# Linear-attention normalisation split over ScalarE, GpSimd and VectorE for the first five token groups, with the sign moved into the block mask

A Trainium2 kernel in raw Bass, reviewed for correctness before it was run.

## The reference

~~~python
import numpy as np
import jax
import jax.numpy as jnp
def _softmax(x, axis=-1):
    return jax.nn.softmax(x, axis=axis)
def _gelu(x):
    return jax.nn.gelu(x, approximate=True)
def _silu(x):
    return jax.nn.silu(x)
def _sigmoid(x):
    return jax.nn.sigmoid(x)
def _layernorm(x, axis=-1, eps=1e-05):
    m = jnp.mean(x, axis=axis, keepdims=True)
    v = jnp.var(x, axis=axis, keepdims=True)
    return (x - m) / jnp.sqrt(v + eps)
def _scatter_add(tgt, idx, src, axis=0):
    return tgt.at[idx].add(src)
def _segment_sum(src, seg, n):
    return jax.ops.segment_sum(src, seg, n)
kernel_name = 'mk_seq_postln_d1_jaxref_r8_e687d2'
def setup_inputs(seed: int=0):
    np.random.seed(seed)
    _w = jnp.asarray
    def _L0_attn_setup():
        import jax, jax.numpy as jnp
        import numpy as np
        DIM = 128
        HEADS = 16
        HEAD_DIM = DIM // HEADS
        FEAT = 32
        B, N = (4, 512)
        def _elu1(x):
            return jnp.where(x > 0, x + 1.0, jnp.exp(x))
        key = jax.random.key(seed)
        k_x, k_qkv, k_proj, k_wo, k_bo = jax.random.split(key, 5)
        x = jax.random.normal(k_x, (B, N, DIM), dtype=jnp.float32)
        w_qkv = jax.random.normal(k_qkv, (DIM, 3 * DIM), dtype=jnp.float32) * (1.0 / np.sqrt(DIM))
        proj_matrix = jax.random.normal(k_proj, (HEADS, HEAD_DIM, FEAT), dtype=jnp.float32) * (1.0 / np.sqrt(HEAD_DIM))
        w_out = jax.random.normal(k_wo, (DIM, DIM), dtype=jnp.float32) * (1.0 / np.sqrt(DIM))
        b_out = jax.random.normal(k_bo, (DIM,), dtype=jnp.float32) * 0.01
        return {'x': x, 'w_qkv': w_qkv, 'proj_matrix': proj_matrix, 'w_out': w_out, 'b_out': b_out}
    _L0_attn_in = _L0_attn_setup()
    def _L0_ffn_setup():
        import jax, jax.numpy as jnp
        import numpy as np
        B, S, H, F, E = (4, 256, 128, 512, 8)
        key = jax.random.key(seed)
        ks = jax.random.split(key, 8)
        s = 1.0 / np.sqrt(H)
        sf = 1.0 / np.sqrt(F)
        return {'x': jax.random.normal(ks[0], (B, S, H), jnp.float32), 'wr': jax.random.uniform(ks[1], (H, E), jnp.float32, -s, s), 'br': jax.random.uniform(ks[2], (E,), jnp.float32, -s, s), 'w1': jax.random.uniform(ks[3], (E, H, F), jnp.float32, -s, s), 'b1': jax.random.uniform(ks[4], (E, F), jnp.float32, -s, s), 'w2': jax.random.uniform(ks[5], (E, F, H), jnp.float32, -sf, sf), 'b2': jax.random.uniform(ks[6], (E, H), jnp.float32, -sf, sf)}
    _L0_ffn_in = _L0_ffn_setup()
    _d = {'L0_attn_x': _L0_attn_in['x'], 'L0_attn_w_qkv': _L0_attn_in['w_qkv'], 'L0_attn_proj_matrix': _L0_attn_in['proj_matrix'], 'L0_attn_w_out': _L0_attn_in['w_out'], 'L0_attn_b_out': _L0_attn_in['b_out'], 'L0_ffn_wr': _L0_ffn_in['wr'], 'L0_ffn_br': _L0_ffn_in['br'], 'L0_ffn_w1': _L0_ffn_in['w1'], 'L0_ffn_b1': _L0_ffn_in['b1'], 'L0_ffn_w2': _L0_ffn_in['w2'], 'L0_ffn_b2': _L0_ffn_in['b2']}
    _x0 = _d['L0_attn_x']
    _d['L0_attn_x'] = jax.random.normal(jax.random.fold_in(jax.random.key(seed), 1), (4, 1024, 128), dtype=_x0.dtype)
    del _x0
    return _d
def reference(L0_attn_x, L0_attn_w_qkv, L0_attn_proj_matrix, L0_attn_w_out, L0_attn_b_out, L0_ffn_wr, L0_ffn_br, L0_ffn_w1, L0_ffn_b1, L0_ffn_w2, L0_ffn_b2):
    def _L0_attn_ref(x, w_qkv, proj_matrix, w_out, b_out):
        import jax, jax.numpy as jnp
        import numpy as np
        DIM = 128
        HEADS = 16
        HEAD_DIM = DIM // HEADS
        FEAT = 32
        B, N = (4, 512)
        def _elu1(x):
            return jnp.where(x > 0, x + 1.0, jnp.exp(x))
        b, n, d = x.shape
        h, hd = (HEADS, HEAD_DIM)
        qkv = x @ w_qkv
        q, k, v = jnp.split(qkv, 3, axis=-1)
        to_heads = lambda t: t.reshape(b, n, h, hd).transpose(0, 2, 1, 3)
        q, k, v = (to_heads(q), to_heads(k), to_heads(v))
        q_proj = _elu1(jnp.einsum('bhnd,hdf->bhnf', q, proj_matrix))
        k_proj = _elu1(jnp.einsum('bhnd,hdf->bhnf', k, proj_matrix))
        kv = jnp.einsum('bhnf,bhnd->bhfd', k_proj, v)
        attn = jnp.einsum('bhnf,bhfd->bhnd', q_proj, kv)
        k_sum = k_proj.sum(axis=2)
        z = 1.0 / (jnp.einsum('bhnf,bhf->bhn', q_proj, k_sum) + 1e-08)
        attn = attn * z[..., None]
        out = attn.transpose(0, 2, 1, 3).reshape(b, n, d)
        return out @ w_out + b_out
    def _L0_ffn_ref(x, wr, br, w1, b1, w2, b2):
        import jax, jax.numpy as jnp
        import numpy as np
        B, S, H, F, E = (4, 256, 128, 512, 8)
        scores = jnp.einsum('bsh,he->bse', x, wr) + br
        expert_id = jnp.argmax(scores, axis=-1)
        h = jnp.einsum('bsh,ehf->ebsf', x, w1) + b1[:, None, None, :]
        h = jax.nn.gelu(h, approximate=False)
        y = jnp.einsum('ebsf,efh->ebsh', h, w2) + b2[:, None, None, :]
        one_hot = jax.nn.one_hot(expert_id, E, dtype=x.dtype)
        out = jnp.einsum('ebsh,bse->bsh', y, one_hot)
        return out
    x = L0_attn_x
    x = _layernorm(x + _L0_attn_ref(x, L0_attn_w_qkv, L0_attn_proj_matrix, L0_attn_w_out, L0_attn_b_out), axis=-1)
    x = _layernorm(x + _L0_ffn_ref(x, L0_ffn_wr, L0_ffn_br, L0_ffn_w1, L0_ffn_b1, L0_ffn_w2, L0_ffn_b2), axis=-1)
    return x
_drawn_inputs = setup_inputs
def setup_inputs(seed=0):
    import zlib
    import numpy as np
    out = dict(_drawn_inputs(seed))
    spreads = {}
    factors = {'L0_ffn_b1': 3.144}
    for name, (base, spread) in spreads.items():
        noise = np.random.default_rng([zlib.crc32(name.encode()), seed]).standard_normal(out[name].shape)
        drawn = base * np.exp(spread * noise) if base else spread * noise
        out[name] = jnp.asarray(drawn.astype(out[name].dtype))
    for name, factor in factors.items():
        out[name] = (out[name] * factor).astype(out[name].dtype)
    return out
~~~

## The kernel before

This version passed the check below.

Parts that the change does not touch are left out, as marked.

~~~python
from contextlib import ExitStack
import concourse.bass as bass
from concourse import mybir
F32 = mybir.dt.float32
F32R = mybir.dt.float32r
BF16 = mybir.dt.bfloat16
I32 = mybir.dt.int32
ALU = mybir.AluOpType
ACT = mybir.ActivationFunctionType
AX = mybir.AxisListType
ENG = mybir.EngineType
P = 128
LN_EPS = 1e-5
DEN_EPS = 1e-8
def build(nc, x, w_qkv, proj, w_out, b_out, wr, br, w1, b1, w2, b2, out):
    B, N, D = x.shape
    H, HD, F = proj.shape
    E, _, FF = w1.shape
    T = B * N // P
    TB = N // P
    GT = 4
    G = T // GT
    NF = H * F
    C = NF // P
    HC = H // C
    CD = HC * HD
    FC = FF // P
    NT = T + E - 1
    CAP = B * N + P
    RW = D + 4
    NO_TOKEN = 1 << 20
# ... lines 32 to 35 left out
    sorted_rows = nc.dram_tensor("sorted_rows", [E * CAP, RW], F32, kind="Internal").ap()
    ctx = ExitStack()
    with ctx:
        def sb(name, shape, dt=F32):
            return ctx.enter_context(nc.sbuf_tensor(name, shape, dt))
        def sem(name):
            return ctx.enter_context(nc.semaphore(name))
        pair = [ctx.enter_context(nc.psum_tensor(f"pair{i}", [P, 1024], F32)) for i in range(3)]
        bank = [pair[i // 2][:, (i % 2) * 512:(i % 2 + 1) * 512] for i in range(6)]
        bank += [ctx.enter_context(nc.psum_tensor(f"bank{i}", [P, 512], F32)) for i in range(6, 8)]
# ... lines 46 to 59 left out
        bout_score = sb("bout_score", [P, E])
        block_mask = sb("block_mask", [P, 2 * D])
        ones_kv = sb("ones_kv", [P, CD])
        den_eps = sb("den_eps", [P, 1])
        zero = sb("zero", [P, 1])
        minus_one = sb("minus_one", [P, 1])
        share = sb("share", [P, 1], BF16)
        wout_sb = sb("wout_sb", [P, D + E])
        bout_sb = sb("bout_sb", [P, D])
        wr_sb = sb("wr_sb", [P, E])
        br_sb = sb("br_sb", [P, E])
        WB = 6
        w1_slot = sb("w1_slot", [P, WB, FF])
        WX = FF + D + FC
        w2_sb = sb("w2_sb", [P, E * WX])
        w2_parts = w2_sb[:, :].rearrange("p (e x) -> p e x", e=E)
        b1_rows = sb("b1_rows", [E * FC, P])
        minus_half = sb("minus_half", [P, 6])
        apart = sb("apart", [P, 408])
        region = sb("region", [P, E])
        region_up = sb("region_up", [P, E])
        x_all = sb("x_all", [P, T, D])
        xT_all = sb("xT_all", [P, 2, T * P], F32R)
        KB = 4
        kfeat = sb("kfeat", [P, KB, NF])
        VB = 2 * GT
        ksum = sb("ksum", [P, 2, NF])
        vals = sb("vals", [P, VB, D + E])
        x_score = sb("x_score", [P, T, E])
        kvT = sb("kvT", [P, 2 * D])
        kv_diag = sb("kv_diag", [P, B * 2 * D])
        QB = 4
        XR = 4
        qexp = sb("qexp", [P, QB, 512])
        qfeat = sb("qfeat", [P, 2, C, 512])
        den_inv = sb("den_inv", [P, 2, 512])
        newton = sb("newton", [P, 512])
        attnT = sb("attnT", [P, 2, GT * P])
        res = sb("res", [P, 2, GT, D])
        stats = sb("stats", [P, GT, 6])
# ... lines 100 to 138 left out
        PR = 8
        PC = 3
        NPF = E * CAP // (P * PR * PC)
        assert NPF * P * PR * PC == E * CAP
        pad_rows = sb("pad_rows", [P, PR, RW])
        XS = 13
# ... lines 145 to 205 left out
        kvT_turned = sem("kvT_turned")
        kv_kept = sem("kv_kept")
        xb_done = sem("xb_done")
        q_pre = sem("q_pre")
        q_exp = sem("q_exp")
        q_done = sem("q_done")
        den_pre = sem("den_pre")
        attn_pre = sem("attn_pre")
        log_ready = sem("log_ready")
        inv_ready = sem("inv_ready")
        newton_ready = sem("newton_ready")
        rden_ready = sem("rden_ready")
        attnT_ready = sem("attnT_ready")
        out_pre = sem("out_pre")
        res_ready = sem("res_ready")
        stats_ready = sem("stats_ready")
        mv_ready = sem("mv_ready")
        ve_ready = sem("ve_ready")
        rstd_ready = sem("rstd_ready")
        shift_ready = sem("shift_ready")
        number_ready = sem("number_ready")
        x1_ready = sem("x1_ready")
        mid_ready = sem("mid_ready")
        scaled_ready = sem("scaled_ready")
        score_ready = sem("score_ready")
# ... lines 231 to 261 left out
        TAB_E, TAB_A, TAB_B, TAB_C = 8, 14, 33, 49
# ... lines 263 to 279 left out
        HALF = NF // 2
        UT, UB = T // 2, TB // 2
        def pair_sums(u):
            return u - (u + 1) // UB if u > 0 else 0
        def summed(u):
            return u % UB < UB - 1
# ... lines 286 to 288 left out
        kvT_part = [pair[i][:, HALF:512] for i in range(3)]
        kv_bank, xT_bank = bank[6], bank[7]
        def kvT_pair(b):
            return ((b + 1) * TB + 4) % 3 if b < B - 1 else 2
        kexp = qexp
        hT = qfeat[:, 0, 2:4, :]
        q_bank = [bank[7], bank[0], bank[1], bank[2]]
        num_bank, den_bank = bank[3], bank[6]
        o_tiles = pair[2][:, :].rearrange("p (a f) -> p a f", a=2)[:, :, 0:2 * (D + E)].rearrange("p a (i f) -> p a i f", i=2)
        def rank_slots(g):
            return bank[5 if g < G - 3 else 7][:, 384:384 + (GT + 1) * E]
        xs_bank, h_bank, y_bank = bank[0], [bank[1], bank[2]], [bank[3], bank[6], bank[4], bank[5]]
        GA, GB = 4, 6
        NA, NB = [-((E * (P - 1) - g * GT * P) // P) for g in (GA, GB)]
        assert NA < XS < NB < NT and (NT - XS) * RW <= T * D and (NB - XS) * RW <= 2 * GT * D
        BATCHES = [range(0, 6), range(29, 32), range(32, 34), range(34, 37)]
        ROOTS = [range(t, t + 4) for t in range(6, 26, 4)] + [range(26, 29)]
        ROOT_OF = {t: n for n, tiles in enumerate(ROOTS) for t in tiles}
        ROOT_STEPS = 12
        ROOT_FROM = {tiles[-1] + 1 + i: (n, 4 * i) for n, tiles in enumerate(ROOTS) for i in range(ROOT_STEPS // 4)}
        ALONE = BATCHES[-1][-1] + 1
        assert ALONE == NT - 2
        LAST_OF = {tiles[-1]: j for j, tiles in enumerate(BATCHES)}
        BATCH_OF = {t: j for j, tiles in enumerate(BATCHES) for t in tiles}
        LAST_ROWS = len(BATCHES[-1])
        MOST_ROWS = max(len(tiles) for tiles in BATCHES)
        NORMALISED_IN = {s: (s - 6,) for s in range(6, 28)}
        NORMALISED_IN |= {28: (22, 23), 29: (24,), 30: (25,), 31: (26,), 32: (27, 28), 33: (29, 30), 34: (31,), 35: (32, 33)}
        POWER_BEFORE = {27: 1, 30: 2, 34: 3}
        assert MOST_ROWS <= 6
        assert sorted(t for tiles in NORMALISED_IN.values() for t in tiles) == list(range(ALONE - LAST_ROWS))
        assert all(BATCHES[BATCH_OF[t]][-1] <= s if t in BATCH_OF else ROOTS[ROOT_OF[t]][-1] + 3 <= s
                   for s, tiles in NORMALISED_IN.items() for t in tiles)
        def row_slot(t):
# ... lines 323 to 391 left out
        def _(pool):
            g_ = nc.gpsimd
            g_.memset(ones_bf[:, :], 1.0)
            g_.memset(share[:, :], 1.0 / P).then_inc(ones_ready, 1)
            g_.memset(ident[:, :], 1.0).then_inc(zeroed, 1)
            g_.memset(head_mask[:, :], 1.0).then_inc(zeroed, 1)
            g_.memset(mean_of[:, :], 1.0 / D)
            g_.memset(zero[:, :], 0.0)
            g_.memset(minus_one[:, :], -1.0)
            g_.memset(den_eps[:, :], DEN_EPS)
            g_.memset(ln_eps[:, :], LN_EPS)
            pool.wait_ge(zeroed, 2)
            g_.affine_select(out=ident[:, :], in_=ident[:, :], compare_op=ALU.is_equal, fill=0.0, base=0,
                             pattern=[[-1, P]], channel_multiplier=1).then_inc(ident_ready, 1)
            g_.affine_select(out=head_mask[:, :], in_=head_mask[:, :], compare_op=ALU.is_ge, fill=0.0, base=0,
                             pattern=[[-HD, H]], channel_multiplier=1).then_inc(zeroed, 1)
            g_.memset(block_mask[:, :], 1.0).then_inc(zeroed, 1)
            g_.memset(before[:, :], 1.0).then_inc(zeroed, 1)
            pool.wait_ge(zeroed, 3)
            g_.affine_select(out=head_mask[:, :], in_=head_mask[:, :], compare_op=ALU.is_ge, fill=0.0, base=HD - 1,
                             pattern=[[HD, H]], channel_multiplier=-1).then_inc(mask_ready, 1)
            g_.memset(ones_kv[:, :], 1.0)
            g_.memset(onehot[:, :, :], 0.0)
            g_.memset(minus_half[:, :], -0.5)
            g_.memset(same_tile[:, :, :], 1.0).then_inc(zeroed, 1)
            g_.memset(ones_e[:, :], 1.0)
            g_.memset(tiles_end[:, :], 0.0)
            g_.memset(second_end[:, :], float(NA))
            pool.wait_ge(zeroed, 6)
            g_.memset(same_tile[:, :, 0:1], 0.0)
            g_.affine_select(out=before[:, :], in_=before[:, :], compare_op=ALU.is_gt, fill=0.0, base=0,
                             pattern=[[1, P]], channel_multiplier=-1)
            g_.affine_select(out=block_mask[:, :], in_=block_mask[:, :], compare_op=ALU.is_ge, fill=0.0, base=0,
                             pattern=[[0, 2 * C], [-F, HC], [0, HD]], channel_multiplier=1).then_inc(zeroed, 1)
            pool.wait_ge(zeroed, 7)
            g_.affine_select(out=block_mask[:, :], in_=block_mask[:, :], compare_op=ALU.is_ge, fill=0.0, base=F - 1,
                             pattern=[[0, 2 * C], [F, HC], [0, HD]], channel_multiplier=-1)
            g_.iota(region[:, :], pattern=[[CAP, E]], base=0, channel_multiplier=0, allow_small_or_imprecise_dtypes=True)
            g_.iota(next_row[:, :], pattern=[[CAP, E]], base=0, channel_multiplier=0, allow_small_or_imprecise_dtypes=True)
            g_.iota(tile_no[:, :], pattern=[[1, NT]], base=0, channel_multiplier=0, allow_small_or_imprecise_dtypes=True)
            g_.iota(region_up[:, :], pattern=[[CAP, E]], base=1 - P, channel_multiplier=0,
                    allow_small_or_imprecise_dtypes=True).then_inc(pool_consts, 1)
            g_.memset(pad_rows[:, :, :], 0.0).then_inc(zeroed, 1)
            pool.wait_ge(zeroed, 8)
            g_.iota(pad_rows[:, :, D:D + 1].bitcast(I32), pattern=[[0, PR], [0, 1]], base=NO_TOKEN, channel_multiplier=0).then_inc(pads_ready, 1)
            g_.memset(x1[:, :, :, :], 0.0).then_inc(zeroed, 1)
            def residual_base(g):
                tiles = slice(g * GT, (g + 1) * GT)
                pool.wait_ge(x_turned, (g + 1) * GT)
                g_.tensor_tensor(x_all[:, tiles, :], x_all[:, tiles, :],
                                 bout_sb[:, :].unsqueeze(1).to_broadcast([P, GT, D]), ALU.add).then_inc(xb_done, 1)
            def score_base(g):
                tiles = slice(g * GT, (g + 1) * GT)
                at = g * GT % VB
                pool.wait_ge(v_ready, (g + 1) * GT)
                pool.wait_ge(wout_ready, 2)
                g_.tensor_tensor(x_score[:, tiles, :], vals[:, at:at + GT, D:D + E],
                                 bout_score[:, :].unsqueeze(1).to_broadcast([P, GT, E]), ALU.add).then_inc(xw_ready, 1)
            def inverse_deviation(g):
                par = g % 2
                pool.wait_ge(ve_ready, g + 1)
                reach(pool, x1_ready, GT * (g - 1))
                g_.tensor_tensor(rstd[:, par, :], var_eps[:, par, :], minus_half[:, 0:GT], ALU.pow).then_inc(rstd_ready, 1)
            def token_numbers(g):
                ring = g % XR
                if g == 0:
                    pool.wait_ge(zeroed, 9)
                if g >= XR:
                    pool.wait_ge(scattered[ring], 16 * GT * (g // XR))
                g_.iota(x1[:, ring, :, D:D + 1].bitcast(I32), pattern=[[P, GT], [0, 1]], base=g * GT * P,
                        channel_multiplier=1).then_inc(number_ready, 1)
            def scatter(g, tiles):
                ring = g % XR
                pool.wait_ge(dest_ready, g + 1)
                pool.wait_ge(number_ready, g + 1)
                if g == 0:
                    pool.wait_ge(prefilled, 16 * NPF)
                for i in tiles:
                    pool.wait_ge(x1_ready, GT * g + i + 1)
                    g_.indirect_dma_start(out=sorted_rows, out_offset=bass.IndirectOffsetOnAxis(ap=dest[:, ring, i:i + 1], axis=0),
                                          in_=x1[:, ring, i, :], in_offset=None).then_inc(scattered[ring], 16)
                    if g >= G - 3 and (i < GT - 1 or g == G - 1):
                        keep_apart()
            def group_step(s):
                if 0 <= s - 4 < G:
                    scatter(s - 4, range(GT))
                if 0 <= s - 2 < G:
                    inverse_deviation(s - 2)
                    token_numbers(s - 2)
            last_token = pool.to_reg(B * N - 1)
            def inverse_deviations(j):
                at = slice(BATCHES[j][0], BATCHES[j][-1] + 1)
                pool.wait_ge(ve3_ready, j + 1)
                g_.tensor_tensor(rstd3[:, at], ve3[:, at], minus_half[:, 0:len(BATCHES[j])], ALU.pow).then_inc(rstd3_ready, 1)
            kept = [0]
            def keep_apart():
                reach(pool, apart_set, kept[0])
                g_.memset(apart[:, :], 0.0).then_inc(apart_set, 1)
                kept[0] += 1
            def store(t):
                pool.wait_ge(y_ready, t + 1)
                g_.indirect_dma_start(out=out_rows, out_offset=bass.IndirectOffsetOnAxis(ap=row_slot(t)[:, D:D + 1].bitcast(I32), axis=0),
                                      in_=row_slot(t)[:, 0:D], in_offset=None, bounds_check=last_token,
# ... lines 495 to 497 left out
            def pair_sum(u):
                n = pair_sums(u)
                pool.wait_ge(k_done, 2 * u + 2)
                reach(pool, ksum_added, n - 1)
                at = 2 * u % KB
                g_.tensor_tensor(ksum[:, n % 2, :], kfeat[:, at, :], kfeat[:, at + 1, :], ALU.add).then_inc(ksum_ready, 1)
            for u in range(UT):
                if summed(u):
                    pair_sum(u)
                if u % 2:
                    score_base(u // 2)
            pool.wait_ge(const_in, 16 * 2)
            for g in range(G):
                residual_base(g)
# ... lines 512 to 531 left out
        def _(pe):
# ... lines 533 to 588 left out
            def turn_kv(b):
                pe.wait_ge(kvT_kept, b + 1)
                pe.wait_ge(k_done, min((b + 1) * TB + 2, T))
                for a in range(2):
                    last = nc.tensor.transpose(kvT_part[kvT_pair(b)][:, a * P:(a + 1) * P], kvT[:, a * P:(a + 1) * P], ident[:, :])
# ... lines 594 to 600 left out
            def score_weights():
# ... lines 602 to 604 left out
                mm(bank[4][:, P + E:P + 2 * E], bout_col[:, :].to_broadcast([P, P]), wr_mid[:, :], start=True, stop=True).then_inc(wout_pre, 1)
            def q_chunk(g, k):
                n = g * C + k
                reach(pe, q_done, n - QB + 1)
# ... lines 609 to 617 left out
            for u in range(UT + 3):
# ... lines 619 to 629 left out
                if 0 <= u - 1 < UT:
# ... lines 631 to 635 left out
                    if u == UT:
                        q_chunk(0, 1)
                    add_kv(2 * u - 1)
            def attend_half(g, a, out, done):
                b = g * GT // TB
                for k in range(C):
                    heads = slice(k * CD, (k + 1) * CD)
                    at = (b * 2 + a) * D + k * CD
                    last = mm(out[heads, :], kv_diag[:, at:at + CD], qfeat[:, g % 2, k, :], start=True, stop=True, skip_group_check=True)
                last.then_inc(done, 1)
            def denominators(g):
                pe.wait_ge(q_done, C * (g + 1))
                pe.wait_ge(kv_kept, B)
                reach(pe, newton_ready, g)
                attend_half(g, 1, den_bank, den_pre)
            def numerators(g):
                reach(pe, attnT_ready, g)
                attend_half(g, 0, num_bank, attn_pre)
            def stay_awake(n, out):
                for _ in range(n):
                    mm(out, ones_bf[:, :], share[:, :].to_broadcast([P, 512]), start=True, stop=True)
            def project(g):
                pe.wait_ge(attnT_ready, g + 1)
                reach(pe, res_ready, g)
                reach(pe, mid_ready, g)
                for i in range(GT):
                    last = mm(o_tiles[:, i // 2, i % 2, :], attnT[:, g % 2, i * P:(i + 1) * P], wout_sb[:, :],
                              start=True, stop=True)
                last.then_inc(out_pre, 1)
# ... lines 665 to 668 left out
                if g < G - 3:
                    pe.wait_ge(mid_ready, g + 2)
                mm(rank_slots(g), before[:, :], onehot[:, :, :].rearrange("p i e -> p (i e)"), start=True, stop=False)
                for i in range(GT):
                    last = mm(rank_slots(g)[:, (i + 1) * E:(GT + 1) * E], ones_bf[:, :],
                              onehot[:, i:i + 1, :].to_broadcast([P, GT - i, E]), start=False, stop=(i == GT - 1))
                last.then_inc(rank_pre, 1)
            def group_step(s):
                if 0 < s < G:
                    q_chunk(s, 0)
                    q_chunk(s, 1)
                    q_chunk(s, 2)
                if 0 <= s - 2 < G:
                    project(s - 2)
                if 0 <= s - 1 < G:
                    denominators(s - 1)
                    numerators(s - 1)
                if s < G:
                    q_chunk(s, 3)
                if 0 <= s - 3 < G:
                    ranks(s - 3)
            w_at = {}
            def weights_of(t):
                w_at[t] = offset(pe, ENG.PE, w_tab, t, (E - 1) * WX)
                if t == 0:
                    pe.wait_ge(ffn_in, 16 * (FC + 1))
            def turn(t):
                pe.wait_ge(xs_loaded[t % XS], 16 * (t // XS + 1))
                reach(pe, xsT_ready, t)
                nc.tensor.transpose(xs_bank[:, 0:P], row_slot(t)[:, 0:D], ident[:, :]).then_inc(xs_turned, 1)
# ... lines 699 to 706 left out
            def down(t):
                if t == 0:
                    pe.wait_ge(attnT_ready, G)
                if t == 2:
                    pe.wait_ge(res_ready, G)
# ... lines 712 to 763 left out
        def _(act):
            a_ = nc.scalar
            a_.preload_act_table_set("natural_log_exp_and_others")
            act.wait_ge(w_turned, 2)
            a_.copy(wT[:, :, :].rearrange("p a b -> p (a b)"), bank[0][:, 0:2 * P]).then_inc(w_turn_kept, 1)
            act.wait_ge(ident_ready, 1)
            a_.copy(wkv_part[:, 0, NF:NF + D], wqkv_sb[:, 2 * D:3 * D]).then_inc(w_high, 1)
            def high_weights(part, of):
                a_.copy(part[:, 0, 0:NF], of).then_inc(w_high, 1)
            act.wait_ge(w_feat_pre, 1)
            high_weights(wkv_part, bank[2][:, :])
            def keep_xT(g):
                act.wait_ge(x_turned, (g + 1) * GT)
                a_.copy(xT_all[:, 0, g * 512:(g + 1) * 512], xT_bank[:, :]).then_inc(xT_high, 1)
            def exp_keys(t):
                act.wait_ge(kv_pre, t + 1)
                reach(act, k_done, t - 2)
                e = kexp[:, t % 3, :].rearrange("p (a f) -> p a f", a=2)
                if t % 2:
                    a_.activation(e, keys[t % 3], ACT.Relu, bias=zero[:, :], scale=-1.0).then_inc(k_neg, 1)
                    act.wait_ge(k_neg, t // 2 + 1)
                    a_.activation(kexp[:, t % 3, :], kexp[:, t % 3, :], ACT.Exp, bias=zero[:, :], scale=-1.0).then_inc(k_exp, 1)
                else:
                    a_.activation(e, keys[t % 3], ACT.Exp).then_inc(k_exp, 1)
            def keep_values(t):
                if t >= VB:
                    act.wait_ge(kv_added, t - VB + 1)
                    act.wait_ge(xw_ready, (t - VB) // GT + 1)
                a_.copy(vals[:, t % VB, :], values[t % 3]).then_inc(v_ready, 1)
            def keep_kvT(b):
                act.wait_ge(kv_added, (b + 1) * TB)
                reach(act, kvT_turned, b)
                a_.copy(kvT[:, :], kv_bank[:, 0:2 * P]).then_inc(kvT_kept, 1)
            def exp_q(g, k):
                n = g * C + k
                act.wait_ge(q_pre, n + 1)
                reach(act, q_done, n - QB + 1)
                if n in (0, 2, 3):
                    act.wait_ge(k_done, (T - 2, 0, T - 1, T)[n])
                a_.activation(qexp[:, (n + 2) % QB, :], q_bank[n % QB][:, :], ACT.Exp, bias=minus_one[:, :]).then_inc(q_exp, 1)
            keep_xT(0)
            act.wait_ge(w_feat_pre, 2)
            high_weights(wq_part, bank[5][:, :])
            act.wait_ge(wout_turned, 1)
            a_.copy(woutT[:, :], bank[4][:, 0:P]).then_inc(woutT_ready, 1)
            for u in range(UT + 2):
                if u == UT + 1:
                    exp_q(0, 0)
                    exp_q(0, 1)
                if u > UB and u % UB == 1:
                    keep_kvT(u // UB - 1)
                if 0 <= u < UT:
                    for t in (2 * u, 2 * u + 1):
                        exp_keys(t)
                        keep_values(t)
                if u % 2 == 0 and u // 2 + 1 < G:
                    keep_xT(u // 2 + 1)
            def inverse(g):
                act.wait_ge(den_pre, g + 1)
                reach(act, rden_ready, g - 1)
                a_.activation(den_inv[:, g % 2, :], den_bank[:, :], ACT.Ln, bias=den_eps[:, :]).then_inc(log_ready, 1)
                act.wait_ge(log_ready, g + 1)
                a_.activation(den_inv[:, g % 2, :], den_inv[:, g % 2, :], ACT.Exp, bias=zero[:, :], scale=-1.0).then_inc(inv_ready, 1)
            def layer_norm(g, tiles=range(GT)):
                par = g % 2
                act.wait_ge(shift_ready, g + 1)
                act.wait_ge(number_ready, g + 1)
                for i in tiles:
                    a_.activation(x1[:, g % XR, i, 0:D], res[:, par, i, :], ACT.Identity,
                                  bias=shift[:, par, i:i + 1], scale=rstd[:, par, i:i + 1]).then_inc(x1_ready, 1)
            def group_step(s):
                if 0 < s < G:
                    exp_q(s, 0)
                    exp_q(s, 1)
                if s < G:
                    exp_q(s, 2)
                if 0 <= s - 3 < G:
                    layer_norm(s - 3)
                if 0 <= s - 1 < G:
                    inverse(s - 1)
                if s < G:
                    exp_q(s, 3)
            w_at = {}
            def keep_rows(t):
                act.wait_ge(xs_turned, t + 1)
                reach(act, hid_pre, t - 1)
                a_.copy(xsT[:, t % 2, :], xs_bank[:, 0:P]).then_inc(xsT_ready, 1)
                w_at[t] = offset(act, ENG.Activation, w_tab, t, (E - 1) * WX)
            def gelu(t):
                if t == 0:
                    act.wait_ge(b1_ready, 1)
                    act.wait_ge(attn_pre, G)
                reach(act, y_pre, t - 1)
                act.wait_ge(hid_pre, t + 1)
                for k in range(FC):
                    a_.activation(hT[:, t % 2, k * P:(k + 1) * P], h_bank[t % 2][:, k * P:(k + 1) * P], ACT.Gelu,
                                  bias=w2_sb[:, bass.ds(w_at[t] + (FF + D + k), 1)]).then_inc(hT_ready, 1)
            def tile_step(s):
# ... lines 862 to 887 left out
            def inverse_deviation(n, tiles):
                at = slice(tiles[0] - ALONE, tiles[-1] + 1 - ALONE)
                act.wait_ge(mv3_ready, tiles[-1] + 1)
                a_.activation(log3[:, at], mv3[:, tiles[0]:tiles[-1] + 1, 1], ACT.Ln, bias=ln_eps[:, :]).then_inc(log3_ready, 1)
                act.wait_ge(log3_ready, n + 1)
                a_.activation(inv3[:, at], log3[:, at], ACT.Exp, bias=zero[:, :], scale=-0.5).then_inc(inv3_ready, 1)
            inverse_deviation(0, (NT - 2,))
            inverse_deviation(1, (NT - 1,))
        @block.vector
        def _(dve):
# ... lines 898 to 903 left out
            v.tensor_tensor(wkv_part[:, 1, NF:NF + D], wqkv_sb[:, 2 * D:3 * D], wkv_part[:, 0, NF:NF + D].bitcast(F32),
                            ALU.subtract).then_inc(w_low, 1)
            def low_weights(part, of):
                v.tensor_tensor(part[:, 1, 0:NF], of, part[:, 0, 0:NF].bitcast(F32), ALU.subtract).then_inc(w_low, 1)
            dve.wait_ge(w_high, 2)
            low_weights(wkv_part, bank[2][:, :])
            dve.wait_ge(wr_mean, 1)
            v.tensor_tensor(wr_mid[:, :], wr_sb[:, :], bank[3][:, 0:E], ALU.subtract).then_inc(wr_mid_ready, 1)
            dve.wait_ge(wr_mid_ready, 1)
            v.tensor_copy(wkv_part[:, 0, NF + D:NF + D + E], wr_mid[:, :]).then_inc(wr_high, 1)
            dve.wait_ge(wr_high, 1)
            v.tensor_tensor(wkv_part[:, 1, NF + D:NF + D + E], wr_mid[:, :], wkv_part[:, 0, NF + D:NF + D + E].bitcast(F32),
                            ALU.subtract).then_inc(wr_low, 1)
            def low_part(g):
                cols = slice(g * 512, (g + 1) * 512)
                dve.wait_ge(xT_high, g + 1)
                v.tensor_tensor(xT_all[:, 1, cols], xT_bank[:, :], xT_all[:, 0, cols].bitcast(F32),
                                ALU.subtract).then_inc(xT_low, 1)
            def features(t):
                e, f, k = [a.rearrange("p (a f) -> p a f", a=2) if a is not keys[t % 3] else a
                           for a in (kexp[:, t % 3, :], kfeat[:, t % KB, :], keys[t % 3])]
                dve.wait_ge(k_exp, t + 1)
                if t % 2 == 0:
                    v.tensor_scalar(kexp[:, t % 3, :], kexp[:, t % 3, :], 1.0, None, ALU.min).then_inc(k_min, 1)
                    dve.wait_ge(k_min, t // 2 + 1)
                if t > TB and t % TB == 4:
# ... lines 930 to 958 left out
            def q_features(g, k):
                n = g * C + k
                dve.wait_ge(q_exp, n + 1)
                reach(dve, attn_pre, g - 1)
                v.scalar_tensor_tensor(qfeat[:, g % 2, k, :], q_bank[n % QB][:, :], 1.0, qexp[:, (n + 2) % QB, :],
                                       ALU.max, ALU.min).then_inc(q_done, 1)
            q_features(0, 0)
            q_features(0, 1)
            keep_kv(B - 1)
            def newton_first(g):
                dve.wait_ge(inv_ready, g + 1)
                v.scalar_tensor_tensor(newton[:, :], den_bank[:, :], DEN_EPS, den_inv[:, g % 2, :],
                                       ALU.add, ALU.mult).then_inc(newton_ready, 1)
            def newton_second(g):
                dve.wait_ge(newton_ready, g + 1)
                v.scalar_tensor_tensor(newton[:, :], newton[:, :], 2.0, den_inv[:, g % 2, :],
                                       ALU.subtract, ALU.mult).then_inc(rden_ready, 1)
            def normalise(g):
                dve.wait_ge(rden_ready, g + 1)
                dve.wait_ge(attn_pre, g + 1)
                reach(dve, out_pre, g - 1)
                v.scalar_tensor_tensor(attnT[:, g % 2, :], num_bank[:, :], -1.0, newton[:, :],
                                       ALU.mult, ALU.mult).then_inc(attnT_ready, 1)
            def add_x(g):
                dve.wait_ge(out_pre, g + 1)
                dve.wait_ge(xb_done, g + 1)
                reach(dve, x1_ready, GT * (g - 1))
                v.tensor_tensor(res[:, g % 2, :, :].rearrange("p (a i) d -> p a i d", a=2), o_tiles[:, :, :, 0:D],
                                x_all[:, g * GT:(g + 1) * GT, :].rearrange("p (a i) d -> p a i d", a=2), ALU.add).then_inc(res_ready, 1)
            def add_x_score(g):
                dve.wait_ge(xw_ready, g + 1)
                v.tensor_tensor(mid_score[:, g % 2, :, :].rearrange("p (a i) d -> p a i d", a=2), o_tiles[:, :, :, D:D + E],
                                x_score[:, g * GT:(g + 1) * GT, :].rearrange("p (a i) d -> p a i d", a=2),
                                ALU.add).then_inc(mid_ready, 1)
            def statistics(g, i):
# ... lines 994 to 1047 left out
                ring = g % XR
                dve.wait_ge(pick_ready, g + 1)
                if g >= XR:
                    dve.wait_ge(scattered[ring], 16 * GT * (g // XR))
                with nc.allow_low_precision(reason="row numbers are exact integers"):
                    v.tensor_reduce(dest[:, ring, :], row_pick[:, :, :], AX.X, ALU.add).then_inc(dest_ready, 1)
            def group_step(s):
                attn, route = 0 <= s - 2 < G, 0 <= s - 3 < G
                if attn:
                    newton_first(s - 2)
                if s > 3:
                    rows(s - 4)
                if attn:
                    newton_second(s - 2)
                if route:
                    scale_scores(s - 3)
                if attn:
                    normalise(s - 2)
                if route:
                    shift_of(s - 3)
                if s:
                    q_features(s - 1, 3)
                if route:
                    bias_scores(s - 3)
                if s:
                    q_features(s, 0)
                if route:
                    best_score(s - 3)
                if s:
                    q_features(s, 1)
                if route:
                    is_best(s - 3)
                q_features(s, 2)
                if route:
                    count_best(s - 3)
                if attn:
                    add_x(s - 2)
                if route:
                    choose(s - 3)
                if attn:
                    add_x_score(s - 2)
                    for i in range(GT):
# ... lines 1090 to 1105 left out
            def used_rows(start):
                tab().tensor_tensor(used_i[:, :], next_row[0:1, :], start[0:1, :], ALU.subtract).then_inc(tab_step, 1)
            def used_tiles():
                tab().tensor_scalar(tiles_i[:, :], used_i[:, :], P.bit_length() - 1, None, ALU.arith_shift_right).then_inc(tab_step, 1)
# ... lines 1110 to 1168 left out
            def normalise_tile(t):
# ... lines 1170 to 1172 left out
                else:
                    dve.wait_ge(rstd3_ready, BATCH_OF[t] + 1)
                v.tensor_scalar(row, row, mv3[:, t, 0:1], rstd3[:, t:t + 1], ALU.subtract, ALU.mult).then_inc(y_ready, 1)
            def normalise_tiles(s):
                for t in NORMALISED_IN.get(s, ()):
# ... lines 1178 to 1215 left out
            q_features(7, 0)
            tab().tensor_scalar(tiles_end[:, :], tiles_end[:, :], float(NA), None, ALU.min).then_inc(tab_step, 1)
            best_score(4)
            q_features(7, 1)
# ... lines 1220 to 1226 left out
            add_x(5)
            tab().tensor_tensor(first_tiles[:, :], tiles_end[:, 1:E + 1], tiles_end[:, 0:E], ALU.subtract).then_inc(tab_step, 1)
            choose(4)
            add_x_score(5)
# ... lines 1231 to 1285 left out
            bias_scores(6)
            tab().tensor_tensor(left[:, :], tiles_f[:, :], first_tiles[:, :], ALU.subtract).then_inc(tab_step, 1)
            add_x(7)
            best_score(6)
            add_x_score(7)
            tab().tensor_tensor_scan(second_end[:, 1:E + 1], ones_e[:, :], left[:, :], float(NA), ALU.mult, ALU.add).then_inc(tab_step, 1)
            statistics(7, 0)
            tab().tensor_scalar(second_end[:, :], second_end[:, :], float(NB), None, ALU.min).then_inc(tab_step, 1)
            is_best(6)
            statistics(7, 1)
            ends_passed(second_end, second, NB - NA)
            count_best(6)
            statistics(7, 2)
            tab().tensor_tensor(second_tiles[:, :], second_end[:, 1:E + 1], second_end[:, 0:E], ALU.subtract).then_inc(tab_step, 1)
            choose(6)
            statistics(7, 3)
            tab().tensor_tensor(both_tiles[:, :], first_tiles[:, :], second_tiles[:, :], ALU.add).then_inc(tab_step, 1)
            moments(7, 0)
            moments(7, 1)
            tab().tensor_tensor(kept[:, :], both_tiles[:, 0:E - 1], first_tiles[:, 1:E], ALU.subtract).then_inc(tab_step, 1)
            moments(7, 2)
            moments(7, 3)
# ... lines 1308 to 1371 left out
            normalise_tiles(6)
            tab().tensor_tensor(left[:, :], tiles_f[:, :], both_tiles[:, :], ALU.subtract).then_inc(tab_step, 1)
            weights_of(8)
            add_row(7)
            tab().tensor_tensor_scan(tiles_end[:, 1:E + 1], ones_e[:, :], left[:, :], float(NB), ALU.mult, ALU.add).then_inc(tab_step, 1)
            add_bias(8)
            tab().tensor_tensor(kept[:, :], tiles_f[:, 0:E - 1], both_tiles[:, 1:E], ALU.subtract).then_inc(tab_step, 1)
            row_statistics(7)
            tab().tensor_scalar(jump[:, :], kept[:, :], -float(P), float(CAP), ALU.mult, ALU.add).then_inc(tab_step, 1)
# ... lines 1381 to 1417 left out
            def normalise_alone(t, n):
                row = row_slot(t)[:, 0:D]
                dve.wait_ge(root_step, 3 * n + 3)
                v.tensor_scalar(row, row, mv3[:, t, 0:1], rstd3[:, t:t + 1], ALU.subtract, ALU.mult).then_inc(y_ready, 1)
            last = BATCHES[-1]
            add_row(NT - 2)
# ... lines 1424 to 1441 left out
_INS = ['L0_attn_x', 'L0_attn_w_qkv', 'L0_attn_proj_matrix', 'L0_attn_w_out', 'L0_attn_b_out', 'L0_ffn_wr',
        'L0_ffn_br', 'L0_ffn_w1', 'L0_ffn_b1', 'L0_ffn_w2', 'L0_ffn_b2']
_OUTS = [((4, 1024, 128), 'float32')]
def kernel(**inputs):
# ... lines 1446 to 1451 left out
    for name in _INS:
        a = _np.ascontiguousarray(inputs[name])
        arrays[f"in_{name}_dram"] = a
        args.append(nc.dram_tensor(f"in_{name}_dram", a.shape, _mybir.dt.from_np(a.dtype), kind="ExternalInput").ap())
    for i, (shape, dtype) in enumerate(_OUTS):
        dt = _mybir.dt.from_np(_np.dtype(dtype))
        args.append(nc.dram_tensor(f"out_{i}_dram", shape, dt, kind="ExternalOutput").ap())
# ... lines 1459 to 1463 left out
~~~

## The change

The change takes work off VectorE in the steady part of the attention loop. For groups 0 to 4, ScalarE copies the numerators out of PSUM into `num_sb`, GpSimd multiplies them by the approximate inverse `den_inv`, and VectorE applies the Newton factor `(newton - 2)` in a single pass, so `newton_second` leaves `group_step`. The minus sign is folded into the numerator half of `block_mask`, and the last three groups keep the old two-pass form with factor 1.0. Copying the numerators early also frees their PSUM bank sooner, and PE issues `q_chunk(s, 3)` ahead of `project` to fill the wait.

~~~diff
--- before.py
+++ after.py
@@ -74,8 +74,9 @@
         w2_sb = sb("w2_sb", [P, E * WX])
         w2_parts = w2_sb[:, :].rearrange("p (e x) -> p e x", e=E)
         b1_rows = sb("b1_rows", [E * FC, P])
         minus_half = sb("minus_half", [P, 6])
+        num_sb = sb("num_sb", [P, 512])
         apart = sb("apart", [P, 408])
         region = sb("region", [P, E])
         region_up = sb("region_up", [P, E])
         x_all = sb("x_all", [P, T, D])
@@ -214,8 +215,9 @@
         log_ready = sem("log_ready")
         inv_ready = sem("inv_ready")
         newton_ready = sem("newton_ready")
         rden_ready = sem("rden_ready")
+        num_kept = sem("num_kept")
         attnT_ready = sem("attnT_ready")
         out_pre = sem("out_pre")
         res_ready = sem("res_ready")
         stats_ready = sem("stats_ready")
@@ -297,8 +299,9 @@
         o_tiles = pair[2][:, :].rearrange("p (a f) -> p a f", a=2)[:, :, 0:2 * (D + E)].rearrange("p a (i f) -> p a i f", i=2)
         def rank_slots(g):
             return bank[5 if g < G - 3 else 7][:, 384:384 + (GT + 1) * E]
         xs_bank, h_bank, y_bank = bank[0], [bank[1], bank[2]], [bank[3], bank[6], bank[4], bank[5]]
+        POOL_GROUPS = G - 3
         GA, GB = 4, 6
         NA, NB = [-((E * (P - 1) - g * GT * P) // P) for g in (GA, GB)]
         assert NA < XS < NB < NT and (NT - XS) * RW <= T * D and (NB - XS) * RW <= 2 * GT * D
         BATCHES = [range(0, 6), range(29, 32), range(32, 34), range(34, 37)]
@@ -404,9 +407,10 @@
             g_.affine_select(out=ident[:, :], in_=ident[:, :], compare_op=ALU.is_equal, fill=0.0, base=0,
                              pattern=[[-1, P]], channel_multiplier=1).then_inc(ident_ready, 1)
             g_.affine_select(out=head_mask[:, :], in_=head_mask[:, :], compare_op=ALU.is_ge, fill=0.0, base=0,
                              pattern=[[-HD, H]], channel_multiplier=1).then_inc(zeroed, 1)
-            g_.memset(block_mask[:, :], 1.0).then_inc(zeroed, 1)
+            g_.memset(block_mask[:, 0:D], -1.0)
+            g_.memset(block_mask[:, D:2 * D], 1.0).then_inc(zeroed, 1)
             g_.memset(before[:, :], 1.0).then_inc(zeroed, 1)
             pool.wait_ge(zeroed, 3)
             g_.affine_select(out=head_mask[:, :], in_=head_mask[:, :], compare_op=ALU.is_ge, fill=0.0, base=HD - 1,
                              pattern=[[HD, H]], channel_multiplier=-1).then_inc(mask_ready, 1)
@@ -451,8 +455,12 @@
                 par = g % 2
                 pool.wait_ge(ve_ready, g + 1)
                 reach(pool, x1_ready, GT * (g - 1))
                 g_.tensor_tensor(rstd[:, par, :], var_eps[:, par, :], minus_half[:, 0:GT], ALU.pow).then_inc(rstd_ready, 1)
+            def numerators_times_inverse(g):
+                pool.wait_ge(inv_ready, g + 1)
+                pool.wait_ge(num_kept, g + 1)
+                g_.tensor_tensor(num_sb[:, :], num_sb[:, :], den_inv[:, g % 2, :], ALU.mult).then_inc(rden_ready, 1)
             def token_numbers(g):
                 ring = g % XR
                 if g == 0:
                     pool.wait_ge(zeroed, 9)
@@ -472,8 +480,10 @@
                                           in_=x1[:, ring, i, :], in_offset=None).then_inc(scattered[ring], 16)
                     if g >= G - 3 and (i < GT - 1 or g == G - 1):
                         keep_apart()
             def group_step(s):
+                if 0 <= s - 2 < POOL_GROUPS:
+                    numerators_times_inverse(s - 2)
                 if 0 <= s - 4 < G:
                     scatter(s - 4, range(GT))
                 if 0 <= s - 2 < G:
                     inverse_deviation(s - 2)
@@ -648,9 +658,11 @@
                 pe.wait_ge(kv_kept, B)
                 reach(pe, newton_ready, g)
                 attend_half(g, 1, den_bank, den_pre)
             def numerators(g):
-                reach(pe, attnT_ready, g)
+                if g > POOL_GROUPS:
+                    pe.wait_ge(attnT_ready, g)
+                reach(pe, num_kept, min(g, POOL_GROUPS))
                 attend_half(g, 0, num_bank, attn_pre)
             def stay_awake(n, out):
                 for _ in range(n):
                     mm(out, ones_bf[:, :], share[:, :].to_broadcast([P, 512]), start=True, stop=True)
@@ -677,14 +689,16 @@
                 if 0 < s < G:
                     q_chunk(s, 0)
                     q_chunk(s, 1)
                     q_chunk(s, 2)
+                if 0 <= s - 2 < POOL_GROUPS:
+                    q_chunk(s, 3)
                 if 0 <= s - 2 < G:
                     project(s - 2)
                 if 0 <= s - 1 < G:
                     denominators(s - 1)
                     numerators(s - 1)
-                if s < G:
+                if s < G and not 0 <= s - 2 < POOL_GROUPS:
                     q_chunk(s, 3)
                 if 0 <= s - 3 < G:
                     ranks(s - 3)
             w_at = {}
@@ -820,11 +834,16 @@
                     keep_xT(u // 2 + 1)
             def inverse(g):
                 act.wait_ge(den_pre, g + 1)
                 reach(act, rden_ready, g - 1)
+                reach(act, newton_ready, g - 1)
                 a_.activation(den_inv[:, g % 2, :], den_bank[:, :], ACT.Ln, bias=den_eps[:, :]).then_inc(log_ready, 1)
                 act.wait_ge(log_ready, g + 1)
                 a_.activation(den_inv[:, g % 2, :], den_inv[:, g % 2, :], ACT.Exp, bias=zero[:, :], scale=-1.0).then_inc(inv_ready, 1)
+            def keep_numerators(g):
+                act.wait_ge(attn_pre, g + 1)
+                reach(act, attnT_ready, g)
+                a_.copy(num_sb[:, :], num_bank[:, :]).then_inc(num_kept, 1)
             def layer_norm(g, tiles=range(GT)):
                 par = g % 2
                 act.wait_ge(shift_ready, g + 1)
                 act.wait_ge(number_ready, g + 1)
@@ -840,8 +859,10 @@
                 if 0 <= s - 3 < G:
                     layer_norm(s - 3)
                 if 0 <= s - 1 < G:
                     inverse(s - 1)
+                if 0 <= s - 1 < POOL_GROUPS:
+                    keep_numerators(s - 1)
                 if s < G:
                     exp_q(s, 3)
             w_at = {}
             def keep_rows(t):
@@ -976,10 +997,14 @@
             def normalise(g):
                 dve.wait_ge(rden_ready, g + 1)
                 dve.wait_ge(attn_pre, g + 1)
                 reach(dve, out_pre, g - 1)
-                v.scalar_tensor_tensor(attnT[:, g % 2, :], num_bank[:, :], -1.0, newton[:, :],
-                                       ALU.mult, ALU.mult).then_inc(attnT_ready, 1)
+                if g < POOL_GROUPS:
+                    v.scalar_tensor_tensor(attnT[:, g % 2, :], newton[:, :], 2.0, num_sb[:, :],
+                                           ALU.subtract, ALU.mult).then_inc(attnT_ready, 1)
+                else:
+                    v.scalar_tensor_tensor(attnT[:, g % 2, :], num_bank[:, :], 1.0, newton[:, :],
+                                           ALU.mult, ALU.mult).then_inc(attnT_ready, 1)
             def add_x(g):
                 dve.wait_ge(out_pre, g + 1)
                 dve.wait_ge(xb_done, g + 1)
                 reach(dve, x1_ready, GT * (g - 1))
@@ -1056,22 +1081,19 @@
                 if attn:
                     newton_first(s - 2)
                 if s > 3:
                     rows(s - 4)
-                if attn:
-                    newton_second(s - 2)
                 if route:
                     scale_scores(s - 3)
-                if attn:
-                    normalise(s - 2)
-                if route:
                     shift_of(s - 3)
                 if s:
                     q_features(s - 1, 3)
                 if route:
                     bias_scores(s - 3)
                 if s:
                     q_features(s, 0)
+                if attn:
+                    normalise(s - 2)
                 if route:
                     best_score(s - 3)
                 if s:
                     q_features(s, 1)
~~~

## The check

The check is the build for the chip, then a run in the instruction-level simulator with its race detector on. The run must end, and the outputs must be finite and agree with the reference within bounds. The ways it can end:

A. it passes
B. a data race: two accesses to the same memory (SBUF, PSUM or DRAM) that nothing orders, a PSUM bank conflict among them
C. a semaphore race: a wait that different increments can meet, or an increment or clear that is not ordered with a wait and can change what the wait sees
D. deadlock or hang: instructions wait on each other for ever, whether the build finds the cycle, the simulator stops, or the run times out
E. NaN or inf turns up in an output or on the way
F. wrong values: finite, but they differ from the reference by more than the check allows
G. a read of memory that was never written or still holds another tile's data, or an access out of bounds
H. the build refuses the kernel: no space, an operand or instruction that the hardware rules do not allow, or a check of the builder such as low-precision accumulation
I. the chip stops the program with an error

## The review, before the run

Sizes: T=32, G=8, C=4, `POOL_GROUPS`=5. The visible tail handles `q_features(7, 0)`, `best_score(4)` and `add_x(5)` by hand, so VectorE's `group_step` covers s=0..6, which is groups 0..4. This matches `POOL_GROUPS`.

**Sign and algebra.** Safe. Columns 0:D of `block_mask` are the a=0 numerators and D:2D the denominators, matching `at = (b * 2 + a) * D`. With num negated, `(newton - 2) * (num * inv)` is positive. In the tail, `num * 1.0 * newton` multiplies two negatives. The unsignalled first memset is covered by the next Pool increment, because waits on `zeroed` already rely on in-order completion.

**`num_bank` (bank 3).** Safe. `keep_numerators` waits `attn_pre, g + 1`. PE refills after `num_kept, min(g, 5)`, and for g=6,7 also after `attnT_ready, g`. For g=5 the last reader is the ACT copy of group 4.

**`num_sb`.** Safe. ACT overwrites it after `attnT_ready, g`. Pool waits `num_kept, g + 1`. VectorE waits `rden_ready, g + 1`, which Pool now raises.

**`den_inv`.** Safe. It now has two independent readers, and `inverse` waits both `rden_ready, g - 1` and `newton_ready, g - 1`.

**`rden_ready` from two engines.** Pool gives counts 1..5 and VectorE 6..8. `normalise(4)` waits for 5 before `newton_second(5)` can issue, so the increments are ordered.

**Deadlock.** None found. `q_chunk(s, 3)` needs `q_done` 4s, from `q_features(s-1, 3)`, which VectorE issues before `normalise(s-2)`. Its `exp_q(s-1, 3)` ends ACT's step s-1, behind `keep_numerators(s-2)`, which needs only PE and VectorE work of step s-1. Pool's product comes first in its step s and needs ACT's step s-1.

**Space.** `num_sb` adds 2 KiB per partition. The visible large tensors leave room, though not all allocations are shown.

**`newton`, the least trusted place.** `newton_first(g)` writes it on VectorE and `normalise(g)` now reads it directly. Formerly `newton_second` began with `dve.wait_ge(newton_ready, g + 1)`, and its own increment of `rden_ready` released `normalise`. Now `rden_ready` comes from Pool, which waits only `inv_ready` and `num_kept`, neither of which depends on `newton_first(g)`. No `newton_ready` wait remains on this VectorE path.

At s=2 the VectorE sequence is:
- `newton_first(0)`, after `inv_ready` 1;
- `q_features(1, 3)`, after `q_exp` 8;
- `q_features(2, 0)`, after `q_exp` 9 and `attn_pre` 1;
- `normalise(0)`, after `rden_ready` 1 and `attn_pre` 1.

None of these waits proves that the first instruction finished. `q_exp` 9 leads back to `exp_q(2, 0)` and `q_chunk(2, 0)`, which need only `q_done` 5, raised in step 1. `attn_pre` 1 is PE's step 1, where `reach(pe, newton_ready, 0)` asks nothing. PE's wait for `newton_ready` 1 is in `denominators(1)`, behind `project(0)`, which itself follows `normalise(0)`.

Later groups are probably shielded. From s=3, `bias_scores` probably waits on `scaled_ready`. Group 0 has no such cover.

Same-engine order is not enough. The Trainium skill's page "VectorE: DVE Perf Modes" says the drain between VectorE instructions does not make a read-after-write safe without a semaphore. It adds that one intervening op hid the effect on silicon, so values may well come out right, but a happens-before detector would still report the pair. This kernel guards such pairs everywhere: `log_ready`, `k_min`, `tab_step`, `zeroed` 9 long after its memset, and even `apart_set` for rewrites of a scratch tile.

The reverse hazard is closed for groups 0 to 4: `newton_first(g+1)` follows `add_x(g)`, whose `out_pre` wait implies `normalise(g)` finished.

Chances: A 17%, B 70%, C 3%, D 4%, E 1%, F 2%, G 1%, H 2%, I 0%.

Forecast: B

## The result

The version failed with a data race.

~~~text
RaceCondition: Single-core race (core 0)
READ(newton) without proper synchronization with prior op WRITE(newton) which is DVE instruction #78, but this READ is only synchronized with DVE instructions through #75.
Prior Instruction I-6143 : DVE TensorScalarPtr wait:S[inv_ready]>=1 out=[dt.float32@newton_set:[[512, 128], [1, 512]]] in=[dt.float32@bank6_set:[[512, 128], [1, 512]], 0.00000001, dt.float32@den_inv_set:[[1024, 128], [1, 512]]] op0=AluOpType.add reverse0=False op1=AluOpType.mult reverse1=False apply_transpose=False is_tensor_scalar_addr=False is_scalar_tensor_tensor=True is_tensor_tensor_scan=False negate_second_output=False  update:S[newton_ready]++1
Current Instruction I-6151 : DVE TensorScalarPtr wait:S[attn_pre]>=1 out=[dt.float32@attnT_set:[[1024, 128], [1, 512]]] in=[dt.float32@newton_set:[[512, 128], [1, 512]], 2, dt.float32@num_sb_set:[[512, 128], [1, 512]]] op0=AluOpType.subtract reverse0=False op1=AluOpType.mult reverse1=False apply_transpose=False is_tensor_scalar_addr=False is_scalar_tensor_tensor=True is_tensor_tensor_scan=False negate_second_output=False  update:S[attnT_ready]++1
~~~

## The repair

A later version passed the same check. Against the failing version:

~~~diff
--- before.py
+++ after.py
@@ -993,18 +993,19 @@
             def newton_second(g):
                 dve.wait_ge(newton_ready, g + 1)
                 v.scalar_tensor_tensor(newton[:, :], newton[:, :], 2.0, den_inv[:, g % 2, :],
                                        ALU.subtract, ALU.mult).then_inc(rden_ready, 1)
             def normalise(g):
                 dve.wait_ge(rden_ready, g + 1)
                 dve.wait_ge(attn_pre, g + 1)
                 reach(dve, out_pre, g - 1)
                 if g < POOL_GROUPS:
+                    dve.wait_ge(newton_ready, g + 1)
                     v.scalar_tensor_tensor(attnT[:, g % 2, :], newton[:, :], 2.0, num_sb[:, :],
                                            ALU.subtract, ALU.mult).then_inc(attnT_ready, 1)
                 else:
                     v.scalar_tensor_tensor(attnT[:, g % 2, :], num_bank[:, :], 1.0, newton[:, :],
                                            ALU.mult, ALU.mult).then_inc(attnT_ready, 1)
             def add_x(g):
                 dve.wait_ge(out_pre, g + 1)
                 dve.wait_ge(xb_done, g + 1)
                 reach(dve, x1_ready, GT * (g - 1))
~~~

## Why

**The lines that cause it.** Before the change, `group_step` issued `newton_first`, `newton_second` and `normalise` in turn. `newton_second` opened with `dve.wait_ge(newton_ready, g + 1)`, and its own completion raised `rden_ready`, on which `normalise` waited. That chain ordered the accesses to `newton` within a group.

The change removes `newton_second` from `group_step`. For `g < POOL_GROUPS`, `normalise` now reads `newton[:, :]` as `newton_first` left it. The wait `dve.wait_ge(rden_ready, g + 1)` keeps its name, but the increment now comes from `numerators_times_inverse` on GpSimd. That function waits for `inv_ready` and `num_kept`, and neither follows from `newton_first(g)`.

**The message.** The prior instruction waits `inv_ready` >= 1, adds 0.00000001 and updates `newton_ready`, so it is `newton_first(0)`. The current one waits `attn_pre` >= 1, subtracts 2 and multiplies by `num_sb`, so it is `normalise(0)`. Both are issued in VectorE's `group_step(2)`.

**The order the reader can prove.**
- `rden_ready` 1 and `attn_pre` 1 lead back to `inv_ready`, `num_kept` and PE's step 1. There `denominators(0)` asks for `q_done` 4.
- `q_features(1, 3)` waits `q_exp` 8. `exp_q(1, 3)` has n=7 and asks for `q_done` 4.
- `q_features(2, 0)` waits `q_exp` 9. `exp_q(2, 0)` has n=8 and asks for `q_done` 8 - 4 + 1 = 5, which `q_features(1, 0)` raises.

The best proof is therefore completion through `q_features(1, 0)`. After it in code order come `q_features(1, 1)`, `q_features(1, 2)` and then `newton_first(0)`. If `newton_first(0)` is #78, `q_features(1, 0)` is #75, exactly the limit the tool prints. This count assumes that the tool numbers VectorE's instructions in code order, that the left-out lines at the end of `group_step` issue nothing at s=1, where both `attn` and `route` are false, and that the left-out lines of `q_chunk` add no later wait.

No other engine supplies the order. In the lines shown, PE first asks for `newton_ready` 1 in `denominators(1)`. In PE's step 2 that comes after `project(0)`, which waits for `normalise(0)`. The new `reach(act, newton_ready, g - 1)` asks for 1 only in `inverse(2)`, one step later.

**The repair.** It is one line, `dve.wait_ge(newton_ready, g + 1)` in the `g < POOL_GROUPS` branch. VectorE alone raises `newton_ready`, once for each group, when `newton_first` completes. The value g + 1 therefore means that the write of group g has landed. This is a real ordering of producer and consumer, not a silencing of the detector. It adds no cycle, because the awaited instruction is earlier on the same queue and its own waits do not depend on `normalise(g)`. The `else` branch is untouched: there VectorE's `newton_second` still raises `rden_ready`.

**What has nothing to do with it.** The sign in `block_mask`, the copy into `num_sb`, the earlier `q_chunk(s, 3)` and the waits on `num_kept` all stay in the passing version.

**Not settled.** The detector stopped at the first pair, so it is not shown whether groups 1 to 4 would also have been reported. At s=3 and later, other VectorE waits may cover the pair through lines left out. The repair covers all five groups either way.

## On a chip

The Trainium skill's page on VectorE performance modes says that same-engine order does not make a read-after-write safe without a semaphore, but that in the measured cases one intervening VectorE operation removed the stale read. By the code, `q_features(1, 3)` and `q_features(2, 0)` stand between `newton_first(0)` and `normalise(0)`, so wrong values on a chip are possible in principle but unlikely on that evidence. No chip run is shown.

## The review in hindsight

The review chose the right letter, the right buffer and the right trip. The deciding step was to ask which engine raises `rden_ready` after the change, rather than to accept that `normalise` still waits on it: "Now `rden_ready` comes from Pool, which waits only `inv_ready` and `num_kept`, neither of which depends on `newton_first(g)`."

It then listed the VectorE waits from the first instruction to the second and traced `rden_ready` 1, `q_exp` 9 and `attn_pre` 1 back. Its statement that `q_chunk(2, 0)` needs "only `q_done` 5, raised in step 1" is, by the count above, the same limit that the tool prints as #75. It also showed that PE's wait on `newton_ready` comes too late to help.

Two remarks cannot be settled from the visible lines. "Later groups are probably shielded" is hedged; it rests on `bias_scores`, whose body is left out above, and the run does not test it. "This kernel guards such pairs everywhere" is stated of a file seen only in part; the quoted examples support a habit, not a rule. Neither remark affected the forecast.

## What to carry to other kernels

When a middle step of a chain moves to another engine and keeps its semaphore, list everything that the old increment proved and check which of it the new incrementer still proves. Here `rden_ready` had also carried "the write of `newton` is finished", and that meaning was lost although the wait stayed in place. Two instructions on one VectorE queue that write and then read the same buffer need a wait that proves, directly or through other waits, the writer's completion, or an explicit drain between them; other instructions between them do not satisfy the race detector unless their waits lead back to that completion.
